# A change to a kernel

A Trainium2 kernel in Tile. Each change is traced through the code before it is run; then its result is given, and at the end why.

## The kernel

This version passes the check below. Parts that the changes do not touch are left out, as marked.

~~~python
from contextlib import ExitStack
import concourse.bass as bass
import concourse.tile as tile
from concourse import mybir
from concourse.masks import make_identity
from concourse._compat import with_exitstack
F32 = mybir.dt.float32
BF16 = mybir.dt.bfloat16
I32 = mybir.dt.int32
U8 = mybir.dt.uint8
AF = mybir.ActivationFunctionType
ALU = mybir.AluOpType
AX = mybir.AxisListType
BIG = 2.0 ** 100
LN_EPS = 1e-5
COS_EPS = 1e-8
THRESHOLD = 0.1
SUM_MAX = 2.0 ** 60
class Weights:
    def __init__(self, nc, const, a):
        P, D, DH = 128, a["x"].shape[2], 64
        self.nc, self.const, self.a = nc, const, a
        self.ident = const.tile([P, P], F32, name="ident")
        make_identity(nc, self.ident)
        self.wm, self.bm = self.load_w("map_wT", "wm"), self.load_b("map_b", "bm")
        self.gt = const.tile([P, P], F32, name="gt")
        nc.vector.memset(self.gt, 0.0)
        for j in range(2):
            nc.scalar.dma_start(out=self.gt[j * DH:(j + 1) * DH, j * DH:(j + 1) * DH], in_=a["gcn_WT"])
        self.gb = const.tile([P, D // P], F32, name="gb")
        nc.scalar.dma_start(out=self.gb, in_=a["gcn_map_b"].rearrange("(c p) -> p c", p=P))
        self.ident_b = const.tile([P, P], BF16, name="ident_b")
        nc.vector.tensor_copy(self.ident_b, self.ident)
        self.ones = const.tile([P, DH], F32, name="ones")
        nc.vector.memset(self.ones, 1.0)
        self.blk32 = const.tile([P, 32], F32, name="blk32")
        nc.vector.memset(self.blk32, 0.0)
        self.sel = const.tile([P, 2, P], F32, name="sel")
        for j in range(2):
            nc.vector.memset(self.blk32[j * DH:(j + 1) * DH, j * 16:(j + 1) * 16], 1.0)
            for k in range(2):
                r = 32 * k + 16 * j
                nc.vector.tensor_add(self.sel[:, k, j * DH:(j + 1) * DH], self.ident[:, r:r + 1].to_broadcast([P, DH]),
                                     self.ident[:, r + DH:r + DH + 1].to_broadcast([P, DH]))
        self.wc = const.tile([P, D // P, D], F32, name="wc")
        self.bc = const.tile([P, D], F32, name="bc")
    def load_w(self, key, name):
        ap = self.a[key]
        t = self.const.tile([128, ap.shape[0] // 128, ap.shape[1]], F32, name=name)
        self.nc.gpsimd.dma_start(out=t, in_=ap.rearrange("(c p) f -> p c f", p=128))
        return t
    def load_seven(self, key, name):
        ap = self.a[key]
        half = ap.shape[0] // 2
        t = self.const.tile([128, 7, half // 128, half], F32, name=name)
        for n, (i, j) in enumerate(((0, 0), (1, 0), (1, 1), (0, 1))):
            block = ap[i * half:(i + 1) * half, j * half:(j + 1) * half]
            self.nc.gpsimd.dma_start(out=t[:, n], in_=block.rearrange("(c p) f -> p c f", p=128))
        return t
    def finish_seven(self, t):
        sub = self.nc.vector.tensor_sub
        sub(t[:, 5], t[:, 2], t[:, 3])
        sub(t[:, 3], t[:, 3], t[:, 0])
        sub(t[:, 4], t[:, 2], t[:, 3])
        sub(t[:, 6], t[:, 1], t[:, 4])
    def load_b(self, key, name):
        ap = self.a[key]
        t = self.const.tile([128, ap.shape[0] // 128], F32, name=name)
        self.nc.scalar.dma_start(out=t, in_=ap.rearrange("(c p) -> p c", p=128))
        return t
    def load_rest(self):
        self.wq, self.bq = self.load_seven("q_wT", "wq"), self.load_b("q_b", "bq")
        self.wk, self.bk = self.load_seven("k_wT", "wk"), self.load_b("k_b", "bk")
        self.wv1 = self.load_w("Wv", "wv1")
        self.wq1, self.wk1 = self.load_w("Wq", "wq1"), self.load_w("Wk", "wk1")
        self.wo1 = self.load_w("Wo", "wo1")
        bo = self.a["bo"]
        self.bo_b = self.const.tile([128, bo.shape[0]], F32, name="bo_b")
        self.nc.gpsimd.dma_start(out=self.bo_b, in_=bass.AP(tensor=bo.tensor, offset=bo.offset,
                                                            ap=[[0, 128], [1, bo.shape[0]]]))
    def load_folded(self, gws):
        gw = self.a["gcn_map_w"].rearrange("(c p) f -> p c f", p=128)
        for k, t in enumerate(gws):
            self.nc.gpsimd.dma_start(out=t, in_=gw[:, 2 * k:2 * k + 2, :])
    def fold(self, gws, gbb, bank):
        nc, P = self.nc, 128
        NKC = self.wc.shape[1]
        nc.vector.tensor_copy(gbb, self.gb[:, :, None].to_broadcast([P, NKC, P]))
        p = bank("p_bc", [P, NKC * P])
        for k in range(NKC):
            nc.tensor.matmul(p[:, k * P:(k + 1) * P], gbb[:, k, :], self.gt, start=True, stop=True)
        nc.vector.tensor_copy(self.bc, p)
        for c in range(NKC):
            p = bank(f"p_wc{c}", [P, NKC * P])
            for k in range(NKC):
                nc.tensor.matmul(p[:, k * P:(k + 1) * P], gws[k // 2][:, k % 2, c * P:(c + 1) * P], self.gt,
                                 start=True, stop=True)
            nc.vector.tensor_copy(self.wc[:, c, :], p)
@with_exitstack
def fast_path(ctx, tc, a, w, chk, out):
    nc = tc.nc
    x, adj = a["x"], a["adj"]
    B, S, D = x.shape
    P, DH = 128, 64
    H0, NKC = D // DH, D // P
    INNER = a["Wq"].shape[1]
    NIC = INNER // P
    NT = S // P
    SCALE = DH ** -0.5
    io = ctx.enter_context(tc.tile_pool(name="io", bufs=4))
    sb2 = ctx.enter_context(tc.tile_pool(name="sb2", bufs=2))
    sb1 = ctx.enter_context(tc.tile_pool(name="sb1", bufs=1))
    small = ctx.enter_context(tc.tile_pool(name="small", bufs=4))
    ring = ctx.enter_context(tc.tile_pool(name="ring", bufs=8, space=bass.MemoryType.PSUM))
# ... lines 115 to 117 left out
    def bank(name, shape=(P, 2, S), dtype=F32):
        return ring.tile(list(shape), dtype, tag="bank", name=name)
    class Graph:
        pass
    def load(i):
        g = Graph()
        g.i, g.last, g.e, g.d = i, i == B - 1, {}, {}
        g.xs = io.tile([P, NT, D], F32, tag="xs", name=f"xs{i}")
        nc.sync.dma_start(out=g.xs, in_=x_t[i])
        g.ad = io.tile([P, NT, S], U8, tag="ad", name=f"ad{i}", bufs=3)
        nc.sync.dma_start(out=g.ad, in_=adj_t[i])
        return g
    def moments(g, tag):
        st = small.tile([P, NT, 6], F32, tag="st", name=f"st{tag}")
        g.mv = small.tile([P, NT, 2], F32, tag="mv", name=f"mv{tag}")
        for t in range(NT):
            nc.vector.bn_stats(st[:, t, :], g.xs[:, t, :])
            nc.vector.bn_aggr(g.mv[:, t, :], st[:, t, :])
        g.rs = small.tile([P, NT], F32, tag="rs", name=f"rs{tag}")
        nc.vector.tensor_scalar_add(g.rs, g.mv[:, :, 1], LN_EPS)
    def deviations(g):
        nc.scalar.activation(g.rs, g.rs, AF.Sqrt)
        nc.vector.reciprocal(g.rs, g.rs)
    def normalized(g, tag):
        g.xn = []
        for t in range(NT):
            xn = sb2.tile([P, D], F32, tag="xn", name=f"xn{tag}_{t}")
            nc.vector.tensor_scalar(xn, g.xs[:, t, :], g.mv[:, t, 0:1], g.rs[:, t:t + 1],
                                    op0=ALU.subtract, op1=ALU.mult)
            g.xn.append(xn)
    def turned(g, tag):
        hT = sb2.tile([P, NKC, S], F32, tag="hT", name=f"hT{tag}")
        for t, xn in enumerate(g.xn):
            p = bank(f"p_t{tag}_{t}", [P, NKC, P])
            for c in range(NKC):
                nc.tensor.transpose(p[:, c, :], xn[:, c * P:(c + 1) * P], w.ident)
            nc.scalar.activation(hT[:, :, t * P:(t + 1) * P], p, AF.Relu)
        return hT
    def features_first(wt, src, ms, name):
        p = bank(name)
        nk = wt.shape[1]
        for n, m in enumerate(ms):
            for c in range(nk):
                nc.tensor.matmul(p[:, n, :], wt[:, c, m * P:(m + 1) * P], src[:, c, :],
                                 start=(c == 0), stop=(c == nk - 1))
        return p
    HC = NKC // 2
    def left_factors(src, name):
        a = [src[:, HC * k:HC * (k + 1), t * P:(t + 1) * P] for t in range(2) for k in range(2)]
        ss = sb1.tile([P, 4, HC, P], F32, tag="ss", name=f"ss{name}")
        nc.gpsimd.tensor_add(ss[:, 0], a[2], a[3])
        nc.gpsimd.tensor_sub(ss[:, 1], ss[:, 0], a[0])
        nc.gpsimd.tensor_sub(ss[:, 2], a[0], a[2])
        nc.gpsimd.tensor_sub(ss[:, 3], a[1], ss[:, 1])
        return a + [ss[:, k] for k in range(4)]
    def seven_products(left, wt, bias, dst, name):
        a11, a12, a21, a22, s1, s2, s3, s4 = left
        opened = set()
        def product(p, region, block, src):
            for f in range(HC):
                for c in range(HC):
                    nc.tensor.matmul(region[:, f, :], wt[:, block, c, f * P:(f + 1) * P], src[:, c, :],
                                     start=p not in opened, stop=True, skip_group_check=True)
                    opened.add(p)
        def biased(region, features, what):
            t = sb2.tile([P, HC, P], F32, tag=f"u{what}", name=f"u{what}{name}")
            for f in range(HC):
                m = HC * features + f
                nc.scalar.activation(t[:, f, :], region[:, f, :], AF.Identity, bias=bias[:, m:m + 1])
            return t
        def out(tokens, features, x, y):
            nc.vector.tensor_add(dst[:, HC * features:HC * (features + 1), tokens * P:(tokens + 1) * P], x, y)
        p24 = bank(f"{name}_24", [P, 2, HC, P])
        product("24", p24[:, 0], 1, a12)
        product("24", p24[:, 1], 6, a22)
        p2 = biased(p24[:, 0], 0, 2)
        p4 = biased(p24[:, 1], 0, 4)
        yield
        pz = bank(f"{name}_z", [P, HC, P])
        product("z", pz, 0, a11)
        out(0, 0, pz, p2)
        p53 = bank(f"{name}_53", [P, 2, HC, P])
        product("53", p53[:, 0], 3, s1)
        product("53", p53[:, 1], 2, s4)
        p5 = biased(p53[:, 0], 1, 5)
        yield
        product("z", pz, 4, s2)
        u4 = sb2.tile([P, HC, P], F32, tag="uu", name=f"uu{name}")
        nc.vector.tensor_add(u4, pz, p5)
        out(0, 1, p53[:, 1], u4)
        yield
        product("z", pz, 5, s3)
        out(1, 1, pz, p5)
        out(1, 0, pz, p4)
    def edges(g):
        g.adb = sb1.tile([P, NT, S], BF16, tag="adb", name=f"adb{g.i}")
        nc.gpsimd.tensor_copy(g.adb, g.ad)
        g.keep = small.tile([P, NT], F32, tag="keep", name=f"keep{g.i}")
        nc.gpsimd.tensor_scalar(g.keep, g.ad[:, :, 0], -1.0, 1.0, op0=ALU.mult, op1=ALU.add)
    def masks(g):
        pa = bank(f"p_a{g.i}", [P, NT, S], BF16)
        for j in range(NT):
            for t in range(NT):
                nc.tensor.transpose(pa[:, j, t * P:(t + 1) * P], g.adb[:, t, j * P:(j + 1) * P], w.ident_b)
        g.mask0 = sb2.tile([P, NT * S], BF16, tag="mask0", name=f"mask0_{g.i}")
        g.mask1 = sb2.tile([P, NT * S], BF16, tag="mask1", name=f"mask1_{g.i}", bufs=3)
        paf = pa.rearrange("p j q -> p (j q)")
        nc.scalar.copy(g.mask1, paf)
        nc.scalar.activation(g.mask0, paf, AF.Copy, scale=-1.0, bias=1.0)
    def mapped(g):
        g.mT = sb1.tile([P, NKC, S], F32, tag="mT", name=f"mT{g.i}")
        g.sq = []
        for n in range(NKC // 2):
            p = features_first(w.wm, g.hT, (2 * n, 2 * n + 1), f"p_m{g.i}_{n}")
            for m in (2 * n, 2 * n + 1):
                nc.vector.tensor_scalar_add(g.mT[:, m, :], p[:, m - 2 * n, :], w.bm[:, m:m + 1])
            sq = sb2.tile([P, 2, S], F32, tag="sq", name=f"sq{g.i}_{n}")
            nc.scalar.activation(sq, g.mT[:, 2 * n:2 * n + 2, :], AF.Square)
            g.sq.append(sq)
        g.left = left_factors(g.mT, f"q{g.i}")
    def messages(g, t):
        if t == 0:
            g.sem = sb2.tile([P, NT, D], F32, tag="sem", name=f"sem{g.i}")
        p = bank(f"p_s{g.i}_{t}", [P, D])
        for c in range(NKC):
            nc.tensor.matmul(p, g.hT[:, c, t * P:(t + 1) * P], w.wc[:, c, :], start=(c == 0), stop=(c == NKC - 1))
        nc.vector.tensor_add(g.sem[:, t, :], p, w.bc)
    def norms(g):
        p = bank(f"p_n{g.i}", [P, S])
        for c in range(NKC):
            nc.tensor.matmul(p[32 * c:32 * (c + 1), :], w.blk32, g.sq[c // 2][:, c % 2, :], start=True, stop=True)
        return p
    def lengths(g, p):
        g.rn = sb1.tile([P, S], F32, tag="rn", name=f"rn{g.i}")
        nc.vector.tensor_scalar_max(g.rn, p, COS_EPS * COS_EPS)
    def spread(g):
        ps = [bank(f"p_b{g.i}_{h}") for h in range(2)]
        for k in range(2):
            for h in range(2):
                r = slice(h * DH, (h + 1) * DH)
                nc.tensor.matmul(ps[h][:, k, :], w.sel[r, k, :], g.rn[r, :], start=True, stop=True)
        g.nT = sb1.tile([P, NKC, S], F32, tag="nT", name=f"nT{g.i}")
        for h in range(2):
            c = slice(2 * h, 2 * h + 2)
            nc.vector.tensor_mul(g.nT[:, c, :], g.mT[:, c, :], ps[h])
    def queries(g):
        g.qT = sb1.tile([P, NKC, S], F32, tag="qT", name=f"qT{g.i}")
        return seven_products(g.left, w.wq, w.bq, g.qT, f"p_q{g.i}")
    def keys(g):
        g.kT = sb1.tile([P, NKC, S], F32, tag="kT", name=f"kT{g.i}")
        return seven_products(g.left, w.wk, w.bk, g.kT, f"p_k{g.i}")
    def products(rows, cols, c, name):
        ps = [bank(f"{name}_{s}", [P, NT, S]) for s in range(2)]
        for j in range(NT):
            for s in range(2):
                h = slice(s * DH, (s + 1) * DH)
                nc.tensor.matmul(ps[s][:, j, :], rows[h, c, j * P:(j + 1) * P], cols[h, c, :], start=True, stop=True)
        return ps
    def exps(ps, mask, name):
        e = sb2.tile([P, 2, NT * S], F32, tag="e", name=f"e{name}", bufs=6)
        for s, p in enumerate(ps):
            nc.scalar.activation(e[:, s, :], p.rearrange("p j q -> p (j q)"), AF.Exp, scale=SCALE)
        nc.vector.tensor_mul(e, e, mask[:, None, :].to_broadcast([P, 2, NT * S]))
        return e
    def far(ps, e):
        for s, p in enumerate(ps):
            nc.vector.scalar_tensor_tensor(e[:, s, :], p.rearrange("p j q -> p (j q)"), THRESHOLD, e[:, s, :],
                                           op0=ALU.is_gt, op1=ALU.mult)
    def halves(e, name):
        d = sb2.tile([P, 2, S], F32, tag="d", name=f"d{name}", bufs=6)
        nc.gpsimd.tensor_add(d, e[:, :, :S], e[:, :, S:])
        return d
    def weighed(av, n, vs, q, h0):
        for j in range(NT):
            for s in range(2):
                nc.tensor.matmul(av[s * DH:(s + 1) * DH, n, :], vs[:, j, (h0 + s) * DH:(h0 + s + 1) * DH],
                                 q[:, s, j * S:(j + 1) * S], start=(j == 0), stop=(j == NT - 1))
    def far_off(g, c, co):
        far(co, g.e[c])
        if not g.last:
            for j in range(NT):
                nc.gpsimd.tensor_add(g.d[c], g.d[c], g.e[c][:, :, j * S:(j + 1) * S])
    def values(g, n):
        av = bank(f"av{g.i}_{n}")
        for c in (2 * n, 2 * n + 1):
            weighed(av, c - 2 * n, g.sem, g.e[c], 2 * c)
        nc.scalar.activation(g.avs[:, 2 * n:2 * n + 2, :], av, AF.Relu)
    def sums(g):
        sm = bank(f"sm{g.i}")
        for n in range(2):
            for k in range(4):
                c, s = 2 * n + k // 2, k % 2
                parts = [g.d[c][:, s, :]]
                if g.last:
                    parts += [g.e[c][:, s, j * S:(j + 1) * S] for j in range(NT)]
                for m, part in enumerate(parts):
                    nc.tensor.matmul(sm[32 * k:32 * (k + 1), n, :], w.ones[:, :32], part,
                                     start=(m == 0), stop=(m == len(parts) - 1))
        nc.scalar.activation(g.sms, sm, AF.Copy, accum_out=chk[:, g.i, 0:1])
    def sums_back(g):
        rt = bank(f"rt{g.i}", [P, NT, 2, P])
        for t in range(NT):
            for n in range(2):
                nc.tensor.transpose(rt[:, t, n, :], g.sms[:, n, t * P:(t + 1) * P], w.ident)
        r = small.tile([P, NT * H0], F32, tag="r", name=f"r{g.i}")
        nc.vector.reciprocal(r, rt.rearrange("p t n (k r) -> p (t n k) r", r=32)[:, :, 0])
        rc = small.tile([P, NT * H0], F32, tag="rc", name=f"rc{g.i}")
        nc.scalar.activation(rc, r, AF.Copy, accum_out=chk[:, g.i, 1:2])
        g.rk = small.tile([P, NT, H0], F32, tag="rk", name=f"rk{g.i}")
        for t in range(NT):
            nc.vector.tensor_scalar_mul(g.rk[:, t, :], r[:, t * H0:(t + 1) * H0], g.keep[:, t:t + 1])
    def heads_back(g):
        for t in range(NT):
            p = bank(f"p_l{g.i}_{t}", [P, NKC, P])
            for c in range(NKC):
                nc.tensor.transpose(p[:, c, :], g.avs[:, c, t * P:(t + 1) * P], w.ident)
            o = sb2.tile([P, H0, DH], F32, tag="o", name=f"o{g.i}_{t}")
            nc.vector.tensor_mul(o, p.rearrange("p c (h d) -> p (c h) d", d=DH),
                                 g.rk[:, t, :, None].to_broadcast([P, H0, DH]))
            nc.gpsimd.tensor_add(g.xs[:, t, :], g.xs[:, t, :], o.rearrange("p h d -> p (h d)"))
    def values1(b):
        av = bank(f"av1_{b.i}")
        for c in range(NIC):
            weighed(av, c, b.v, b.e1[c], 2 * c)
        b.avs1 = sb1.tile([P, NIC, S], F32, tag="avs1", name=f"avs1_{b.i}")
        nc.scalar.copy(b.avs1, av)
    def sums1(b):
        zb = bank(f"zb{b.i}")
        for c in range(NIC):
            for s in range(2):
                parts = [b.e1[c][:, s, j * S:(j + 1) * S] for j in range(NT)] if b.last else [b.d1[c][:, s, :]]
                for m, part in enumerate(parts):
                    nc.tensor.matmul(zb[s * DH:(s + 1) * DH, c, :], w.ones, part,
                                     start=(m == 0), stop=(m == len(parts) - 1))
        b.z = sb1.tile([P, NIC, S], F32, tag="z", name=f"z{b.i}")
        nc.scalar.activation(b.z, zb, AF.Copy, accum_out=chk[:, b.i, 2:3])
    def divided(b):
        rz = b.rz = sb1.tile([P, NIC, S], F32, tag="rz", name=f"rz{b.i}")
        nc.vector.reciprocal(rz, b.z)
        b.oT = sb1.tile([P, NIC, S], F32, tag="oT", name=f"oT{b.i}")
        nc.vector.tensor_mul(b.oT, b.avs1, rz)
    def result(b, t):
        p = bank(f"p_o{b.i}_{t}", [P, D])
        for c in range(NIC):
            nc.tensor.matmul(p, b.oT[:, c, t * P:(t + 1) * P], w.wo1[:, c, :], start=(c == 0), stop=(c == NIC - 1))
        nc.vector.tensor_add(b.xs[:, t, :], p, b.xs[:, t, :])
    def period(i):
        g = graphs.get(i) if i < B else None
        b, nx, n2 = graphs.get(i - 1), graphs.get(i + 1), graphs.get(i + 2)
        if g:
            spread(g)
            for c in range(NKC):
                g.e[c] = exps(products(g.kT, g.qT, c, f"sc0_{i}_{c}"), g.mask0, f"0_{i}_{c}")
                g.d[c] = halves(g.e[c], f"0_{i}_{c}")
        if nx:
            mapped(nx)
        co, sc = {}, {}
# ... lines 375 to 381 left out
        if b:
            b.e1 = [exps(sc[k], b.mask1, f"1_{b.i}_{k}") for k in range(NIC)]
# ... lines 384 to 388 left out
        if nx:
            messages(nx, 0)
            q = queries(nx)
            for _ in range(3):
                next(q)
            messages(nx, 1)
            next(q, None)
# ... lines 396 to 402 left out
        if g:
            g.avs = sb1.tile([P, NKC, S], F32, tag="wide", name=f"avs{i}")
            g.sms = sb1.tile([P, 2, S], F32, tag="sms", name=f"sms{i}")
# ... lines 406 to 412 left out
        if b:
            nc.scalar.activation(b.z, b.rz, AF.Copy, accum_out=chk[:, b.i, 3:4])
# ... lines 415 to 432 left out
        if b:
# ... lines 434 to 442 left out
        if nx:
            next(k, None)
# ... lines 445 to 447 left out
        if g:
            g.v = sb1.tile([P, NT, INNER], F32, tag="v", name=f"v{i}")
# ... lines 450 to 455 left out
            g.q1T = sb1.tile([P, NIC, S], F32, tag="q1T", name=f"q1T{i}")
            g.k1T = sb1.tile([P, NIC, S], F32, tag="k1T", name=f"k1T{i}")
            nc.scalar.copy(g.q1T, features_first(w.wq1, hT, range(NIC), f"p_q1{i}"))
            nc.scalar.copy(g.k1T, features_first(w.wk1, hT, range(NIC), f"p_k1{i}"))
        if n2:
            masks(n2)
            n2.hT = turned(n2, f"0_{n2.i}")
    with tc.manual_schedule():
        graphs = {0: load(0)}
        gws = [sb2.tile([P, 2, D], F32, tag="e", name=f"gw{k}", bufs=6) for k in range(2)]
# ... lines 466 to 468 left out
        def first(n):
            edges(graphs[n])
            moments(graphs[n], f"0_{n}")
            deviations(graphs[n])
            normalized(graphs[n], f"0_{n}")
            masks(graphs[n])
            graphs[n].hT = turned(graphs[n], f"0_{n}")
        first(0)
        g = graphs[0]
        mapped(g)
        w.fold(gws, sb2.tile([P, NKC, P], F32, tag="o", name="gbb"), bank)
        for t in (w.wq, w.wk):
            w.finish_seven(t)
# ... lines 482 to 485 left out
        messages(g, 0)
        messages(g, 1)
        q, k = queries(g), keys(g)
        for step in (q, k) * 4:
            next(step, None)
# ... lines 491 to 495 left out
def general_path(ctx, tc, a, w, out):
    nc = tc.nc
    x, adj = a["x"], a["adj"]
    B, S, D = x.shape
    P, DH = 128, 64
    H0, NKC = D // DH, D // P
    INNER = a["Wq"].shape[1]
    H1, NIC = INNER // DH, INNER // P
    NT = S // P
    SCALE = DH ** -0.5
    one = ctx.enter_context(tc.tile_pool(name="gone", bufs=1))
    wq = one.tile([P, NKC, D], F32, tag="gwq", name="gwq")
    nc.sync.dma_start(out=wq, in_=a["q_wT"].rearrange("(c p) f -> p c f", p=P))
    wk = one.tile([P, NKC, D], F32, tag="gwk", name="gwk")
    nc.sync.dma_start(out=wk, in_=a["k_wT"].rearrange("(c p) f -> p c f", p=P))
    two = ctx.enter_context(tc.tile_pool(name="gtwo", bufs=2))
    small = ctx.enter_context(tc.tile_pool(name="gsmall", bufs=4))
    ps2 = ctx.enter_context(tc.tile_pool(name="gps2", bufs=2, space=bass.MemoryType.PSUM))
    ps1 = ctx.enter_context(tc.tile_pool(name="gps1", bufs=4, space=bass.MemoryType.PSUM))
    blk = one.tile([P, P], F32, tag="gblk", name="gblk")
# ... lines 516 to 521 left out
    def bank(name, shape):
        return ps1.tile(shape, F32, tag="gbank", name=name)
    def norm_relu_T(xs, tag):
        hT = one.tile([P, NKC, S], F32, tag="ghT", name=f"ghT{tag}")
        for t in range(NT):
            st = small.tile([P, 6], F32, tag="gst", name=f"gst{tag}_{t}")
            mv = small.tile([P, 2], F32, tag="gmv", name=f"gmv{tag}_{t}")
            rs = small.tile([P, 1], F32, tag="grs", name=f"grs{tag}_{t}")
# ... lines 530 to 534 left out
            xn = two.tile([P, D], F32, tag="gxn", name=f"gxn{tag}_{t}")
# ... lines 536 to 540 left out
        return hT
    def features_first(wt, src, m, name):
        p = bank(name, [P, S])
        nk = wt.shape[1]
        for c in range(nk):
            nc.tensor.matmul(p, wt[:, c, m * P:(m + 1) * P], src[:, c, :], start=(c == 0), stop=(c == nk - 1))
        return p
    def tokens_first(wt, src, t, name):
        nk, width = wt.shape[1], wt.shape[2]
        p = bank(name, [P, width])
        for c in range(nk):
            nc.tensor.matmul(p, src[:, c, t * P:(t + 1) * P], wt[:, c, :], start=(c == 0), stop=(c == nk - 1))
        return p
    def exp_scores(neg, qT, kT, t, c0, name, sums=None):
        sc = ps2.tile([P, 2, 2, S], F32, tag="gsc", name=f"gsc{name}")
# ... lines 556 to 562 left out
        mx = small.tile([P, 2, 2], F32, tag="gmx", name=f"gmx{name}")
        nc.vector.tensor_reduce(mx, sc, AX.X, ALU.max)
        nc.vector.tensor_scalar_mul(mx, mx, -SCALE)
        e = two.tile([P, 2, 2, S], F32, tag="ge", name=f"ge{name}")
# ... lines 567 to 572 left out
    def mix(e, v, h0, name):
        eT = two.tile([P, 2, 2, NT, P], F32, tag="geT", name=f"geT{name}")
# ... lines 575 to 588 left out
    with tc.For_i(0, B) as b:
        xs = one.tile([P, NT, D], F32, tag="gxs", name="gxs")
        nc.sync.dma_start(out=xs, in_=x_t[:, bass.ds(b * NT, NT), :])
        ad = one.tile([P, NT, S], U8, tag="gad", name="gad")
        nc.sync.dma_start(out=ad, in_=adj_t[:, bass.ds(b * NT, NT), :])
        neg0 = one.tile([P, NT, S], BF16, tag="gneg0", name="gneg0")
        nc.gpsimd.tensor_scalar(neg0, ad, -BIG, 0.0, op0=ALU.mult, op1=ALU.add)
        neg1 = one.tile([P, NT, S], BF16, tag="gneg1", name="gneg1")
        nc.gpsimd.tensor_scalar(neg1, ad, -1.0, BIG, op0=ALU.add, op1=ALU.mult)
        keep = one.tile([P, NT], F32, tag="gkeep", name="gkeep")
        nc.gpsimd.tensor_scalar(keep, ad[:, :, 0], -1.0, 1.0, op0=ALU.mult, op1=ALU.add)
        hT = norm_relu_T(xs, "0")
        mT = one.tile([P, NKC, S], F32, tag="gmT", name="gmT")
        nT = one.tile([P, NKC, S], F32, tag="gnT", name="gnT")
        for m in range(NKC):
            p = features_first(w.wm, hT, m, f"gp_m{m}")
            nc.vector.tensor_scalar_add(mT[:, m, :], p, w.bm[:, m:m + 1])
        sem = one.tile([P, NT, H0, DH + 1], F32, tag="gsem", name="gsem")
        nc.gpsimd.memset(sem[:, :, :, DH:], 1.0)
        for t in range(NT):
            p = tokens_first(w.wc, hT, t, f"gp_s{t}")
            nc.vector.tensor_add(sem[:, t, :, :DH], p.rearrange("p (h d) -> p h d", d=DH),
                                 w.bc.rearrange("p (h d) -> p h d", d=DH))
        for m in range(NKC):
            sq = two.tile([P, S], F32, tag="gsq", name=f"gsq{m}")
# ... lines 614 to 616 left out
            rn = two.tile([P, S], F32, tag="grn", name=f"grn{m}")
# ... lines 618 to 621 left out
        qT = one.tile([P, NKC, S], F32, tag="gqT", name="gqT")
        kT = one.tile([P, NKC, S], F32, tag="gkT", name="gkT")
# ... lines 624 to 628 left out
        for t in range(NT):
            for g in range(H0 // 4):
                name = f"0_{t}_{g}"
                zs = small.tile([P, 4], F32, tag="gzs", name=f"gzs{name}")
                e = exp_scores(neg0, qT, kT, t, 2 * g, name, sums=zs)
                co = ps2.tile([P, 2, 2, S], F32, tag="gsc", name=f"gco{name}")
# ... lines 635 to 641 left out
                r = small.tile([P, 4], F32, tag="gr", name=f"gr{name}")
# ... lines 643 to 645 left out
                o = two.tile([P, 4, DH], F32, tag="go", name=f"go{name}")
# ... lines 647 to 650 left out
        hT = norm_relu_T(xs, "1")
        for t in range(NT):
            nc.gpsimd.tensor_add(xs[:, t, :], xs[:, t, :], w.bo_b)
        q1T = one.tile([P, NIC, S], F32, tag="gq1T", name="gq1T")
        k1T = one.tile([P, NIC, S], F32, tag="gk1T", name="gk1T")
# ... lines 656 to 658 left out
        v = one.tile([P, NT, H1, DH + 1], F32, tag="gv", name="gv")
# ... lines 660 to 663 left out
        for t in range(NT):
# ... lines 665 to 667 left out
            r = small.tile([P, 4], F32, tag="gr", name=f"gr{name}")
            nc.vector.reciprocal(r, av[:, :, DH])
            o = two.tile([P, 4, DH], F32, tag="go", name=f"go{name}")
# ... lines 671 to 675 left out
            oT = two.tile([P, NIC, P], F32, tag="goT", name=f"goT{name}")
# ... lines 677 to 680 left out
            y = two.tile([P, D], F32, tag="gy", name=f"gy{name}")
# ... lines 682 to 704 left out
):
# ... lines 706 to 708 left out
    P = 128
    const = ctx.enter_context(tc.tile_pool(name="const", bufs=1))
    w = Weights(nc, const, a)
    B = x.shape[0]
    chk = const.tile([P, B, 4], F32, name="chk")
    nc.vector.memset(chk, 0.0)
    fast_path(tc, a, w, chk, out)
    bad = const.tile([1, 1], I32, name="bad")
    with tc.tile_pool(name="fps", bufs=1, space=bass.MemoryType.PSUM) as psum:
        nc.vector.tensor_single_scalar(chk, chk, SUM_MAX, op=ALU.is_le)
        ok = const.tile([P, 1], F32, name="ok")
        nc.vector.tensor_reduce(ok, chk, AX.XY, ALU.min)
        p = psum.tile([1, P], F32, name="p_ok")
        nc.tensor.transpose(p, ok, w.ident)
        low = const.tile([1, 1], F32, name="low")
# ... lines 724 to 727 left out
_INS = ["x", "adj", "L0_gnn_map_w", "L0_gnn_map_b", "L0_gnn_q_w", "L0_gnn_q_b", "L0_gnn_k_w", "L0_gnn_k_b",
        "L0_gnn_gcn_map_w", "L0_gnn_gcn_map_b", "L0_gnn_gcn_W", "L1_gnn_Wq", "L1_gnn_Wk", "L1_gnn_Wv",
        "L1_gnn_Wo", "L1_gnn_bo"]
_TRANSPOSED = {"L0_gnn_map_w", "L0_gnn_q_w", "L0_gnn_k_w", "L0_gnn_gcn_W"}
def kernel(**inputs):
# ... lines 733 to 739 left out
    for name in _INS:
# ... lines 741 to 743 left out
        args.append(nc.dram_tensor(f"in_{name}_dram", a.shape, _mybir.dt.from_np(a.dtype), kind="ExternalInput").ap())
    o = nc.dram_tensor("out_0_dram", inputs["x"].shape, _mybir.dt.float32, kind="ExternalOutput").ap()
# ... lines 746 to 750 left out
~~~

## The check

Each version is built for the chip and then run in the instruction-level simulator with its race detector on. The run must end, and the outputs must be finite and agree with the reference within bounds. A version can fail by a data race, a semaphore race, a deadlock, NaN or inf, wrong values, a read of memory that it has not written, or a refusal by the build. The simulator fills memory that was never written with NaN and refuses most reads of bytes that still belong to an earlier tile. Tile gives a tile its slot at its first write; tiles of one tag take their slots in the order in which the code first writes them, while other ready work may be reordered; a deadlock over slots is found when the kernel is built.

## Change 1, to the kernel above

~~~diff
--- before.py
+++ after.py
@@ -17,12 +17,13 @@
 THRESHOLD = 0.1
 SUM_MAX = 2.0 ** 60
 class Weights:
+    BLOCKS = ((0, 0), (1, 0), (1, 1), (0, 1))
     def __init__(self, nc, const, a):
         P, D, DH = 128, a["x"].shape[2], 64
         self.nc, self.const, self.a = nc, const, a
         self.ident = const.tile([P, P], F32, name="ident")
         make_identity(nc, self.ident)
-        self.wm, self.bm = self.load_w("map_wT", "wm"), self.load_b("map_b", "bm")
+        self.wm, self.bm = self.load_seven("map_wT", "wm"), self.load_b("map_b", "bm")
         self.gt = const.tile([P, P], F32, name="gt")
         nc.vector.memset(self.gt, 0.0)
         for j in range(2):
@@ -42,7 +43,11 @@
                 r = 32 * k + 16 * j
                 nc.vector.tensor_add(self.sel[:, k, j * DH:(j + 1) * DH], self.ident[:, r:r + 1].to_broadcast([P, DH]),
                                      self.ident[:, r + DH:r + DH + 1].to_broadcast([P, DH]))
-        self.wc = const.tile([P, D // P, D], F32, name="wc")
+        self.two = const.tile([P, 2, 32], F32, name="two")
+        nc.vector.memset(self.two, 0.0)
+        for n in range(2):
+            nc.vector.memset(self.two[:, n, n:n + 1], 1.0)
+        self.wc = const.tile([P, 7, D // P // 2, D // 2], F32, name="wc")
         self.bc = const.tile([P, D], F32, name="bc")
     def load_w(self, key, name):
         ap = self.a[key]
@@ -53,7 +58,7 @@
         ap = self.a[key]
         half = ap.shape[0] // 2
         t = self.const.tile([128, 7, half // 128, half], F32, name=name)
-        for n, (i, j) in enumerate(((0, 0), (1, 0), (1, 1), (0, 1))):
+        for n, (i, j) in enumerate(self.BLOCKS):
             block = ap[i * half:(i + 1) * half, j * half:(j + 1) * half]
             self.nc.gpsimd.dma_start(out=t[:, n], in_=block.rearrange("(c p) f -> p c f", p=128))
         return t
@@ -82,20 +87,28 @@
         gw = self.a["gcn_map_w"].rearrange("(c p) f -> p c f", p=128)
         for k, t in enumerate(gws):
             self.nc.gpsimd.dma_start(out=t, in_=gw[:, 2 * k:2 * k + 2, :])
-    def fold(self, gws, gbb, bank):
+    def fold(self, gws, bank, put):
         nc, P = self.nc, 128
-        NKC = self.wc.shape[1]
+        NKC = self.gb.shape[1]
+        for c in range(NKC):
+            p = bank(f"p_wc{c}", [P, NKC * P])
+            for k in range(NKC):
+                nc.tensor.matmul(p[:, k * P:(k + 1) * P], gws[k // 2][:, k % 2, c * P:(c + 1) * P], self.gt,
+                                 start=True, stop=True)
+            put(c, p)
+    def fold_bias(self, gbb, bank):
+        nc, P = self.nc, 128
+        NKC = self.gb.shape[1]
         nc.vector.tensor_copy(gbb, self.gb[:, :, None].to_broadcast([P, NKC, P]))
         p = bank("p_bc", [P, NKC * P])
         for k in range(NKC):
             nc.tensor.matmul(p[:, k * P:(k + 1) * P], gbb[:, k, :], self.gt, start=True, stop=True)
         nc.vector.tensor_copy(self.bc, p)
-        for c in range(NKC):
-            p = bank(f"p_wc{c}", [P, NKC * P])
-            for k in range(NKC):
-                nc.tensor.matmul(p[:, k * P:(k + 1) * P], gws[k // 2][:, k % 2, c * P:(c + 1) * P], self.gt,
-                                 start=True, stop=True)
-            nc.vector.tensor_copy(self.wc[:, c, :], p)
+    def put_seven(self, c, p):
+        i, k = divmod(c, self.wc.shape[2])
+        half = self.wc.shape[3]
+        for j in range(2):
+            self.nc.vector.tensor_copy(self.wc[:, self.BLOCKS.index((i, j)), k, :], p[:, j * half:(j + 1) * half])
 @with_exitstack
 def fast_path(ctx, tc, a, w, chk, out):
     nc = tc.nc
@@ -146,7 +159,7 @@
                                     op0=ALU.subtract, op1=ALU.mult)
             g.xn.append(xn)
     def turned(g, tag):
-        hT = sb2.tile([P, NKC, S], F32, tag="hT", name=f"hT{tag}")
+        hT = sb1.tile([P, NKC, S], F32, tag="hT", name=f"hT{tag}")
         for t, xn in enumerate(g.xn):
             p = bank(f"p_t{tag}_{t}", [P, NKC, P])
             for c in range(NKC):
@@ -162,90 +175,91 @@
                                  start=(c == 0), stop=(c == nk - 1))
         return p
     HC = NKC // 2
-    def left_factors(src, name):
+    def left_factors(src, tag, name):
         a = [src[:, HC * k:HC * (k + 1), t * P:(t + 1) * P] for t in range(2) for k in range(2)]
-        ss = sb1.tile([P, 4, HC, P], F32, tag="ss", name=f"ss{name}")
+        ss = sb1.tile([P, 4, HC, P], F32, tag=tag, name=f"{tag}{name}")
         nc.gpsimd.tensor_add(ss[:, 0], a[2], a[3])
         nc.gpsimd.tensor_sub(ss[:, 1], ss[:, 0], a[0])
         nc.gpsimd.tensor_sub(ss[:, 2], a[0], a[2])
         nc.gpsimd.tensor_sub(ss[:, 3], a[1], ss[:, 1])
         return a + [ss[:, k] for k in range(4)]
-    def seven_products(left, wt, bias, dst, name):
+    def seven_products(left, wt, bias, dst, name, tokens_first=False):
         a11, a12, a21, a22, s1, s2, s3, s4 = left
         opened = set()
         def product(p, region, block, src):
-            for f in range(HC):
-                for c in range(HC):
+            for c in range(HC):
+                if tokens_first:
+                    nc.tensor.matmul(region, src[:, c, :], wt[:, block, c, :],
+                                     start=p not in opened, stop=True, skip_group_check=True)
+                    opened.add(p)
+                    continue
+                for f in range(HC):
                     nc.tensor.matmul(region[:, f, :], wt[:, block, c, f * P:(f + 1) * P], src[:, c, :],
                                      start=p not in opened, stop=True, skip_group_check=True)
                     opened.add(p)
+        shape = [P, HC * P] if tokens_first else [P, HC, P]
         def biased(region, features, what):
-            t = sb2.tile([P, HC, P], F32, tag=f"u{what}", name=f"u{what}{name}")
+            t = sb2.tile(shape, F32, tag=f"u{what}", name=f"u{what}{name}")
+            if tokens_first:
+                nc.vector.tensor_add(t, region, bias[:, features * HC * P:(features + 1) * HC * P])
+                return t
             for f in range(HC):
                 m = HC * features + f
                 nc.scalar.activation(t[:, f, :], region[:, f, :], AF.Identity, bias=bias[:, m:m + 1])
             return t
         def out(tokens, features, x, y):
-            nc.vector.tensor_add(dst[:, HC * features:HC * (features + 1), tokens * P:(tokens + 1) * P], x, y)
-        p24 = bank(f"{name}_24", [P, 2, HC, P])
+            if tokens_first:
+                d = dst[:, tokens, HC * P * features:HC * P * (features + 1)]
+            else:
+                d = dst[:, HC * features:HC * (features + 1), tokens * P:(tokens + 1) * P]
+            nc.vector.tensor_add(d, x, y)
+        p24 = bank(f"{name}_24", [P, 2] + shape[1:])
         product("24", p24[:, 0], 1, a12)
         product("24", p24[:, 1], 6, a22)
         p2 = biased(p24[:, 0], 0, 2)
         p4 = biased(p24[:, 1], 0, 4)
         yield
-        pz = bank(f"{name}_z", [P, HC, P])
+        pz = bank(f"{name}_z", shape)
         product("z", pz, 0, a11)
         out(0, 0, pz, p2)
-        p53 = bank(f"{name}_53", [P, 2, HC, P])
+        p53 = bank(f"{name}_53", [P, 2] + shape[1:])
         product("53", p53[:, 0], 3, s1)
         product("53", p53[:, 1], 2, s4)
         p5 = biased(p53[:, 0], 1, 5)
         yield
         product("z", pz, 4, s2)
-        u4 = sb2.tile([P, HC, P], F32, tag="uu", name=f"uu{name}")
+        u4 = sb2.tile(shape, F32, tag="uu", name=f"uu{name}")
         nc.vector.tensor_add(u4, pz, p5)
         out(0, 1, p53[:, 1], u4)
         yield
         product("z", pz, 5, s3)
         out(1, 1, pz, p5)
         out(1, 0, pz, p4)
+        yield
     def edges(g):
-        g.adb = sb1.tile([P, NT, S], BF16, tag="adb", name=f"adb{g.i}")
-        nc.gpsimd.tensor_copy(g.adb, g.ad)
+        adb = sb1.tile([P, NT, S], BF16, tag="adb", name=f"adb{g.i}")
+        nc.gpsimd.tensor_scalar(adb, g.ad, -1.0, 1.0, op0=ALU.mult, op1=ALU.add)
         g.keep = small.tile([P, NT], F32, tag="keep", name=f"keep{g.i}")
-        nc.gpsimd.tensor_scalar(g.keep, g.ad[:, :, 0], -1.0, 1.0, op0=ALU.mult, op1=ALU.add)
-    def masks(g):
-        pa = bank(f"p_a{g.i}", [P, NT, S], BF16)
-        for j in range(NT):
-            for t in range(NT):
-                nc.tensor.transpose(pa[:, j, t * P:(t + 1) * P], g.adb[:, t, j * P:(j + 1) * P], w.ident_b)
-        g.mask0 = sb2.tile([P, NT * S], BF16, tag="mask0", name=f"mask0_{g.i}")
-        g.mask1 = sb2.tile([P, NT * S], BF16, tag="mask1", name=f"mask1_{g.i}", bufs=3)
-        paf = pa.rearrange("p j q -> p (j q)")
-        nc.scalar.copy(g.mask1, paf)
-        nc.scalar.activation(g.mask0, paf, AF.Copy, scale=-1.0, bias=1.0)
+        nc.gpsimd.tensor_copy(g.keep, adb[:, :, 0])
+        g.mask = sb2.tile([P, NT, S], BF16, tag="mask", name=f"mask{g.i}", bufs=3)
+        for t in range(NT):
+            nc.sync.dma_start_transpose(out=g.mask[:, :, t * P:(t + 1) * P], in_=adb[:, t, :])
     def mapped(g):
         g.mT = sb1.tile([P, NKC, S], F32, tag="mT", name=f"mT{g.i}")
-        g.sq = []
-        for n in range(NKC // 2):
-            p = features_first(w.wm, g.hT, (2 * n, 2 * n + 1), f"p_m{g.i}_{n}")
-            for m in (2 * n, 2 * n + 1):
-                nc.vector.tensor_scalar_add(g.mT[:, m, :], p[:, m - 2 * n, :], w.bm[:, m:m + 1])
-            sq = sb2.tile([P, 2, S], F32, tag="sq", name=f"sq{g.i}_{n}")
-            nc.scalar.activation(sq, g.mT[:, 2 * n:2 * n + 2, :], AF.Square)
-            g.sq.append(sq)
-        g.left = left_factors(g.mT, f"q{g.i}")
-    def messages(g, t):
-        if t == 0:
-            g.sem = sb2.tile([P, NT, D], F32, tag="sem", name=f"sem{g.i}")
-        p = bank(f"p_s{g.i}_{t}", [P, D])
-        for c in range(NKC):
-            nc.tensor.matmul(p, g.hT[:, c, t * P:(t + 1) * P], w.wc[:, c, :], start=(c == 0), stop=(c == NKC - 1))
-        nc.vector.tensor_add(g.sem[:, t, :], p, w.bc)
+        return seven_products(g.left_h, w.wm, w.bm, g.mT, f"p_m{g.i}")
+    def squares(g):
+        g.sq = sb1.tile([P, NKC, S], F32, tag="sq", name=f"sq{g.i}")
+        for n in range(2):
+            c = slice(2 * n, 2 * n + 2)
+            nc.scalar.activation(g.sq[:, c, :], g.mT[:, c, :], AF.Square)
+        g.left_m = left_factors(g.mT, "sm", g.i)
+    def messages(g):
+        g.sem = sb2.tile([P, NT, D], F32, tag="sem", name=f"sem{g.i}")
+        return seven_products(g.left_h, w.wc, w.bc, g.sem, f"p_s{g.i}", tokens_first=True)
     def norms(g):
         p = bank(f"p_n{g.i}", [P, S])
         for c in range(NKC):
-            nc.tensor.matmul(p[32 * c:32 * (c + 1), :], w.blk32, g.sq[c // 2][:, c % 2, :], start=True, stop=True)
+            nc.tensor.matmul(p[32 * c:32 * (c + 1), :], w.blk32, g.sq[:, c, :], start=True, stop=True)
         return p
     def lengths(g, p):
         g.rn = sb1.tile([P, S], F32, tag="rn", name=f"rn{g.i}")
@@ -262,10 +276,10 @@
             nc.vector.tensor_mul(g.nT[:, c, :], g.mT[:, c, :], ps[h])
     def queries(g):
         g.qT = sb1.tile([P, NKC, S], F32, tag="qT", name=f"qT{g.i}")
-        return seven_products(g.left, w.wq, w.bq, g.qT, f"p_q{g.i}")
+        return seven_products(g.left_m, w.wq, w.bq, g.qT, f"p_q{g.i}")
     def keys(g):
         g.kT = sb1.tile([P, NKC, S], F32, tag="kT", name=f"kT{g.i}")
-        return seven_products(g.left, w.wk, w.bk, g.kT, f"p_k{g.i}")
+        return seven_products(g.left_m, w.wk, w.bk, g.kT, f"p_k{g.i}")
     def products(rows, cols, c, name):
         ps = [bank(f"{name}_{s}", [P, NT, S]) for s in range(2)]
         for j in range(NT):
@@ -273,12 +287,17 @@
                 h = slice(s * DH, (s + 1) * DH)
                 nc.tensor.matmul(ps[s][:, j, :], rows[h, c, j * P:(j + 1) * P], cols[h, c, :], start=True, stop=True)
         return ps
-    def exps(ps, mask, name):
+    def exps(ps, name):
         e = sb2.tile([P, 2, NT * S], F32, tag="e", name=f"e{name}", bufs=6)
         for s, p in enumerate(ps):
             nc.scalar.activation(e[:, s, :], p.rearrange("p j q -> p (j q)"), AF.Exp, scale=SCALE)
-        nc.vector.tensor_mul(e, e, mask[:, None, :].to_broadcast([P, 2, NT * S]))
         return e
+    def masked(e, mask, edges):
+        m = mask.rearrange("p j q -> p (j q)")[:, None, :].to_broadcast([P, 2, NT * S])
+        if edges:
+            nc.vector.scalar_tensor_tensor(e, m, 0.5, e, op0=ALU.is_lt, op1=ALU.mult)
+        else:
+            nc.vector.tensor_mul(e, e, m)
     def far(ps, e):
         for s, p in enumerate(ps):
             nc.vector.scalar_tensor_tensor(e[:, s, :], p.rearrange("p j q -> p (j q)"), THRESHOLD, e[:, s, :],
@@ -303,7 +322,7 @@
             weighed(av, c - 2 * n, g.sem, g.e[c], 2 * c)
         nc.scalar.activation(g.avs[:, 2 * n:2 * n + 2, :], av, AF.Relu)
     def sums(g):
-        sm = bank(f"sm{g.i}")
+        sm = bank(f"sm{g.i}", [P, S])
         for n in range(2):
             for k in range(4):
                 c, s = 2 * n + k // 2, k % 2
@@ -311,27 +330,26 @@
                 if g.last:
                     parts += [g.e[c][:, s, j * S:(j + 1) * S] for j in range(NT)]
                 for m, part in enumerate(parts):
-                    nc.tensor.matmul(sm[32 * k:32 * (k + 1), n, :], w.ones[:, :32], part,
-                                     start=(m == 0), stop=(m == len(parts) - 1))
+                    nc.tensor.matmul(sm[32 * k:32 * (k + 1), :], w.two[:, n, :], part,
+                                     start=(n == 0 and m == 0), stop=(n == 1 and m == len(parts) - 1))
         nc.scalar.activation(g.sms, sm, AF.Copy, accum_out=chk[:, g.i, 0:1])
     def sums_back(g):
-        rt = bank(f"rt{g.i}", [P, NT, 2, P])
-        for t in range(NT):
-            for n in range(2):
-                nc.tensor.transpose(rt[:, t, n, :], g.sms[:, n, t * P:(t + 1) * P], w.ident)
-        r = small.tile([P, NT * H0], F32, tag="r", name=f"r{g.i}")
-        nc.vector.reciprocal(r, rt.rearrange("p t n (k r) -> p (t n k) r", r=32)[:, :, 0])
-        rc = small.tile([P, NT * H0], F32, tag="rc", name=f"rc{g.i}")
+        rt = bank(f"rt{g.i}", [P, NT, P])
+        for t in range(NT):
+            nc.tensor.transpose(rt[:, t, :], g.sms[:, t * P:(t + 1) * P], w.ident)
+        r = small.tile([P, NT, 2, 4], F32, tag="r", name=f"r{g.i}")
+        nc.vector.reciprocal(r, rt.rearrange("p t (k n) -> p t n k", n=32)[:, :, :2, :])
+        rc = small.tile([P, NT, 2, 4], F32, tag="rc", name=f"rc{g.i}")
         nc.scalar.activation(rc, r, AF.Copy, accum_out=chk[:, g.i, 1:2])
         g.rk = small.tile([P, NT, H0], F32, tag="rk", name=f"rk{g.i}")
         for t in range(NT):
-            nc.vector.tensor_scalar_mul(g.rk[:, t, :], r[:, t * H0:(t + 1) * H0], g.keep[:, t:t + 1])
+            nc.vector.tensor_scalar_mul(g.rk[:, t, :], r[:, t].rearrange("p n k -> p (n k)"), g.keep[:, t:t + 1])
     def heads_back(g):
         for t in range(NT):
             p = bank(f"p_l{g.i}_{t}", [P, NKC, P])
             for c in range(NKC):
                 nc.tensor.transpose(p[:, c, :], g.avs[:, c, t * P:(t + 1) * P], w.ident)
-            o = sb2.tile([P, H0, DH], F32, tag="o", name=f"o{g.i}_{t}")
+            o = sb2.tile([P, H0, DH], F32, tag="xn", name=f"o{g.i}_{t}")
             nc.vector.tensor_mul(o, p.rearrange("p c (h d) -> p (c h) d", d=DH),
                                  g.rk[:, t, :, None].to_broadcast([P, H0, DH]))
             nc.gpsimd.tensor_add(g.xs[:, t, :], g.xs[:, t, :], o.rearrange("p h d -> p (h d)"))
@@ -352,25 +370,35 @@
         b.z = sb1.tile([P, NIC, S], F32, tag="z", name=f"z{b.i}")
         nc.scalar.activation(b.z, zb, AF.Copy, accum_out=chk[:, b.i, 2:3])
     def divided(b):
-        rz = b.rz = sb1.tile([P, NIC, S], F32, tag="rz", name=f"rz{b.i}")
-        nc.vector.reciprocal(rz, b.z)
-        b.oT = sb1.tile([P, NIC, S], F32, tag="oT", name=f"oT{b.i}")
-        nc.vector.tensor_mul(b.oT, b.avs1, rz)
+        nc.vector.reciprocal(b.z, b.z)
+        nc.vector.tensor_mul(b.avs1, b.avs1, b.z)
     def result(b, t):
         p = bank(f"p_o{b.i}_{t}", [P, D])
         for c in range(NIC):
-            nc.tensor.matmul(p, b.oT[:, c, t * P:(t + 1) * P], w.wo1[:, c, :], start=(c == 0), stop=(c == NIC - 1))
+            nc.tensor.matmul(p, b.avs1[:, c, t * P:(t + 1) * P], w.wo1[:, c, :], start=(c == 0), stop=(c == NIC - 1))
         nc.vector.tensor_add(b.xs[:, t, :], p, b.xs[:, t, :])
     def period(i):
         g = graphs.get(i) if i < B else None
         b, nx, n2 = graphs.get(i - 1), graphs.get(i + 1), graphs.get(i + 2)
+        def off_edges(cs):
+            for c in cs if g else ():
+                masked(g.e[c], g.mask, edges=False)
+                g.d[c] = halves(g.e[c], f"0_{i}_{c}")
         if g:
             spread(g)
             for c in range(NKC):
-                g.e[c] = exps(products(g.kT, g.qT, c, f"sc0_{i}_{c}"), g.mask0, f"0_{i}_{c}")
-                g.d[c] = halves(g.e[c], f"0_{i}_{c}")
+                g.e[c] = exps(products(g.kT, g.qT, c, f"sc0_{i}_{c}"), f"0_{i}_{c}")
+        off_edges(range(NKC - 1))
         if nx:
-            mapped(nx)
+            m, s = mapped(nx), messages(nx)
+            next(m)
+            next(m)
+        off_edges([NKC - 1])
+        if nx:
+            next(m)
+            next(s)
+            next(m)
+            squares(nx)
         co, sc = {}, {}
         for c in range(NKC):
             if g:
@@ -380,19 +408,19 @@
             if g and c < 2:
                 far_off(g, c, co[c])
         if b:
-            b.e1 = [exps(sc[k], b.mask1, f"1_{b.i}_{k}") for k in range(NIC)]
+            b.e1 = [exps(sc[k], f"1_{b.i}_{k}") for k in range(NIC)]
+            for k in range(NIC):
+                masked(b.e1[k], b.mask, edges=True)
             if not b.last:
                 b.d1 = [halves(b.e1[k], f"1_{b.i}_{k}") for k in range(NIC)]
         if g:
             far_off(g, 2, co[2])
             far_off(g, 3, co[3])
         if nx:
-            messages(nx, 0)
+            next(s)
             q = queries(nx)
-            for _ in range(3):
-                next(q)
-            messages(nx, 1)
-            next(q, None)
+            for step in (q, q, s, q, s, q):
+                next(step)
         if n2:
             edges(n2)
             moments(n2, f"0_{n2.i}")
@@ -402,7 +430,7 @@
             divided(b)
         if g:
             g.avs = sb1.tile([P, NKC, S], F32, tag="wide", name=f"avs{i}")
-            g.sms = sb1.tile([P, 2, S], F32, tag="sms", name=f"sms{i}")
+            g.sms = sb1.tile([P, S], F32, tag="sms", name=f"sms{i}")
             values(g, 0)
             values(g, 1)
             sums(g)
@@ -411,7 +439,7 @@
             k = keys(nx)
             next(k)
         if b:
-            nc.scalar.activation(b.z, b.rz, AF.Copy, accum_out=chk[:, b.i, 3:4])
+            nc.scalar.activation(b.z, b.z, AF.Copy, accum_out=chk[:, b.i, 3:4])
         if g:
             sums_back(g)
             heads_back(g)
@@ -430,6 +458,7 @@
             normalized(g, f"1_{i}")
         if nx:
             nc.scalar.activation(nx.rn, nx.rn, AF.Sqrt)
+        nc.scalar.activation(spare, spare, AF.Exp)
         if b:
             for t in range(NT):
                 result(b, t)
@@ -441,7 +470,7 @@
             for t in range(NT):
                 nc.gpsimd.tensor_add(g.xs[:, t, :], g.xs[:, t, :], w.bo_b)
         if nx:
-            next(k, None)
+            next(k)
             nc.vector.reciprocal(nx.rn, nx.rn)
         if n2:
             normalized(n2, f"0_{n2.i}")
@@ -458,9 +487,13 @@
             nc.scalar.copy(g.q1T, features_first(w.wq1, hT, range(NIC), f"p_q1{i}"))
             nc.scalar.copy(g.k1T, features_first(w.wk1, hT, range(NIC), f"p_k1{i}"))
         if n2:
-            masks(n2)
-            n2.hT = turned(n2, f"0_{n2.i}")
+            normal_input(n2)
+    def normal_input(g):
+        g.hT = turned(g, f"0_{g.i}")
+        g.left_h = left_factors(g.hT, "sh", g.i)
     with tc.manual_schedule():
+        spare = small.tile([P, 1], F32, tag="spare", name="spare", bufs=1)
+        nc.vector.memset(spare, 0.0)
         graphs = {0: load(0)}
         gws = [sb2.tile([P, 2, D], F32, tag="e", name=f"gw{k}", bufs=6) for k in range(2)]
         w.load_folded(gws)
@@ -471,23 +504,28 @@
             moments(graphs[n], f"0_{n}")
             deviations(graphs[n])
             normalized(graphs[n], f"0_{n}")
-            masks(graphs[n])
-            graphs[n].hT = turned(graphs[n], f"0_{n}")
+            normal_input(graphs[n])
         first(0)
+        w.finish_seven(w.wm)
         g = graphs[0]
-        mapped(g)
-        w.fold(gws, sb2.tile([P, NKC, P], F32, tag="o", name="gbb"), bank)
-        for t in (w.wq, w.wk):
-            w.finish_seven(t)
+        m = mapped(g)
+        next(m)
+        next(m)
+        next(m)
+        w.fold(gws, bank, w.put_seven)
+        next(m)
+        squares(g)
+        w.fold_bias(sb2.tile([P, NKC, P], F32, tag="xn", name="gbb"), bank)
+        w.finish_seven(w.wc)
         p_n = norms(g)
         lengths(g, p_n)
         nc.scalar.activation(g.rn, g.rn, AF.Sqrt)
         nc.vector.reciprocal(g.rn, g.rn)
-        messages(g, 0)
-        messages(g, 1)
-        q, k = queries(g), keys(g)
-        for step in (q, k) * 4:
-            next(step, None)
+        for t in (w.wq, w.wk):
+            w.finish_seven(t)
+        q, k, s = queries(g), keys(g), messages(g)
+        for step in (s, q, k) * 4:
+            next(step)
         if B > 1:
             first(1)
         for i in range(B + 1):
@@ -506,6 +544,11 @@
     one = ctx.enter_context(tc.tile_pool(name="gone", bufs=1))
     wq = one.tile([P, NKC, D], F32, tag="gwq", name="gwq")
     nc.sync.dma_start(out=wq, in_=a["q_wT"].rearrange("(c p) f -> p c f", p=P))
+    wm = one.tile([P, NKC, D], F32, tag="gwm", name="gwm")
+    nc.sync.dma_start(out=wm, in_=a["map_wT"].rearrange("(c p) f -> p c f", p=P))
+    wc = one.tile([P, NKC, D], F32, tag="gwc", name="gwc")
+    gws = [one.tile([P, 2, D], F32, tag=f"ggw{k}", name=f"ggw{k}") for k in range(2)]
+    w.load_folded(gws)
     wk = one.tile([P, NKC, D], F32, tag="gwk", name="gwk")
     nc.sync.dma_start(out=wk, in_=a["k_wT"].rearrange("(c p) f -> p c f", p=P))
     two = ctx.enter_context(tc.tile_pool(name="gtwo", bufs=2))
@@ -586,6 +629,7 @@
                     nc.tensor.matmul(av[:, j, :], eT[:, s, i, k, :], v[:, k, h0 + j, :],
                                      start=(k == 0), stop=(k == NT - 1))
         return av
+    w.fold(gws, bank, lambda c, p: nc.vector.tensor_copy(wc[:, c, :], p))
     with tc.For_i(0, B) as b:
         xs = one.tile([P, NT, D], F32, tag="gxs", name="gxs")
         nc.sync.dma_start(out=xs, in_=x_t[:, bass.ds(b * NT, NT), :])
@@ -601,12 +645,12 @@
         mT = one.tile([P, NKC, S], F32, tag="gmT", name="gmT")
         nT = one.tile([P, NKC, S], F32, tag="gnT", name="gnT")
         for m in range(NKC):
-            p = features_first(w.wm, hT, m, f"gp_m{m}")
+            p = features_first(wm, hT, m, f"gp_m{m}")
             nc.vector.tensor_scalar_add(mT[:, m, :], p, w.bm[:, m:m + 1])
         sem = one.tile([P, NT, H0, DH + 1], F32, tag="gsem", name="gsem")
         nc.gpsimd.memset(sem[:, :, :, DH:], 1.0)
         for t in range(NT):
-            p = tokens_first(w.wc, hT, t, f"gp_s{t}")
+            p = tokens_first(wc, hT, t, f"gp_s{t}")
             nc.vector.tensor_add(sem[:, t, :, :DH], p.rearrange("p (h d) -> p h d", d=DH),
                                  w.bc.rearrange("p (h d) -> p h d", d=DH))
         for m in range(NKC):
~~~

### Trace

1. The diff in order.
   - `BLOCKS` becomes a class attribute. `wm` and `wc` become seven-block tiles, and `two` [128,2,32] is new.
   - `fold` takes a `put` callback. `fold_bias` and `put_seven` are new.
   - `hT` moves to one slot, and `left_factors` gets tags `sm` and `sh`.
   - `seven_products` gains `tokens_first`, a c-outer loop and a fourth `yield`.
   - `edges` builds 1-adj and DMA-transposes it into `mask` (3 slots).
   - `mapped` and `messages` become generators. `squares` is new, and `sq` has one slot.
   - `exps` is split from `masked`. `sums` and `sums_back` are packed into [128,S].
   - `o` and `gbb` take tag `xn`. `divided` works in place.
   - `period` is reordered, and `spare` with a repeated Exp is added.
   - The prologue interleaves `s, q, k`. The general path loads its own `wm` and folds its own `wc`.

2. Sizes. The bank [P,2,S] in F32 must fit 2 KiB, and the blocks are 128 tokens, so S=256 and NT=2. `HC*P` matches the half weight for D=512, so NKC=4 and HC=2. INNER=256 fits `zb`.

3. Do the seven blocks line up? `put_seven(c)` for c=0 gives (i,k)=(0,0), writing blocks 0 and 3. For c=2 it gives (1,0), writing blocks 1 and 2. `load_seven` places the same quarters, and `finish_seven(w.wc)` follows both folds, before `messages`. `finish_seven(w.wm)` precedes the first `next(m)`. This closes.

4. Do the accumulation flags survive the c-outer loop? The first product in bank 24 has start=True, which clears the whole bank's bits. f=1 at c=0 then meets clear bits and overwrites, and c=1 adds. The second region likewise overwrites first. The Trainium skill's PSUM page gives this as the idiom: first_mm only on the first matmul in that bank and quadrant. With tokens first, the region is [128,256], lhsT is [128,128] and rhs is [128,256], so the shapes agree. The add `out(0,1,p53[:,1],u4)` has one PSUM input.

5. Yield counts. In the prologue `m` takes 3+1 nexts, and `(s,q,k)*4` gives four each. In `period`, `m` takes 2+1+1, `s` takes 1+1+2 and `q` takes 4. The middle nexts of `k` are left out. No printed count reaches StopIteration.

6. The packed sums. `two[:,n,:]` has column n equal to 1, so row 32k+n holds the sum for head 4n+k. start is True only at n=0, m=0 per quadrant, and the quadrants are separate. `r` is ordered t,n,k, and flattening (n k) gives head 4n+k. Only rows 0 and 1 of each 32 are inverted, so the zeros are not reached. Closed.

7. Masks. `mask` = 1-adj transposed. Off-edge scores multiply by it, and edge scores use `is_lt 0.5`. Both transposes issue from SP, one stream. Input is bf16 and destination SBUF, as the skill's DMA page asks. Three slots hold i, i+1 and i+2, since b's last `masked` precedes `edges(n2)`.

8. Single-slot `hT`, `sh`, `sm`: in a period, nx's products from `hT` and `sh` end before the second-layer `turned`. Its readers precede `normal_input(n2)`. `k`'s visible last next precedes the next period's `squares`. Closed.

9. SBUF. Const is four seven-block weights at 14336 = 57344, plus second-layer weights 16384, `bc` and `bo_b` 4096, and smaller tiles about 3072: about 80900 B. Fast pools:
   - io 17920.
   - sb2 60416 (`xn` 4096, four u tags 8192, `mask` 3072, `sem` 8192, `e` 24576, `d` 12288).
   - sb1 50176 (nine 4096, three 1024, five 2048).
   - small about 1440.

   The sum is about 210850 B plus 16B for `chk`, against about 212800 B. It fits for B up to about 118; B is not printed.

10. Do the u tags hold three generators at once? They come from `sb2`, with `bufs=2`, and all three generators share u2, u4, u5 and uu. The old prologue ran two. The new one is `for step in (s, q, k) * 4`. Trip 1: s writes its u4 on VectorE (slot A), q writes its u4 on ScalarE (slot B), and k's u4 on ScalarE is third. A slot is freed by the last reader, `out(1, 0, pz, p4)`, in step 4. So k's p4 waits for s step 4, or for q step 4.

11. Is that wait satisfiable? Follow the queues in the code's order.
    - ScalarE: q p2, q p4, k p2, k p4, then q p5, k p5.
    - VectorE: s p2, s p4, s out00, s p5, q out00, k out00, s uu, s out01, q uu (reads q p5), and only later s out11, s out10.

    k p2 is fine: its u2 slot comes free at s out00, which needs only PE work. k p4 needs s out10 on VectorE. That sits behind q uu, which needs q p5 on ScalarE, which sits behind k p4. This is a cycle. q's u4 slot comes free still later.

12. Could another order break it? Only if q p5 were moved ahead of k p4 on ScalarE. The block is under `with tc.manual_schedule():`, whose hand interleaving indicates that code order is kept. The Trainium skill's PSUM page states that ScalarE and VectorE queues are strict FIFO, so the chip does not move it either. If the builder does reorder ready work there, the cycle opens; the printed lines do not settle this.

13. Do the period's interleavings share the fault? First m and s are open, two; m ends before q starts, so s and q are open, two. k starts after both end. Only the prologue exceeds the slots.

14. PSUM in the prologue: nine banks are named over eight slots, but the ninth can reuse s's bank 24, whose reads are s p2 and s p4. No second cycle arises there.

15. `spare`: memset 0, then `activation(spare, spare, AF.Exp)` once per period, unconditionally. The values run 1, 2.718, 15.15, about 3.8e6, then exp of that, which overflows fp32 to inf. This happens on the fifth period, so B of 4 or more yields inf on the way. Nothing resets it, though no output reads it. This is a fault in the run, after the build.

16. In-place `divided`: the reciprocal of `b.z` precedes the multiply, and the check copy later reads 1/z as before. The general path's `fold` reads `gws` loaded by `load_folded`, and `bc` is filled by `fold_bias`. Closed.

17. Weighing. Two faults stand. The slot cycle of u4 in the prologue is met first, at the build, if code order is kept. The growing `spare` is met in the run if the build passes and B is at least 4. The forecast is a deadlock over slots, with inf as the second possibility.

Verdict before the run: it deadlocks (chance of passing: 17 in 100).

### Result

The version deadlocked.

~~~text
DeadlockException: Deadlock detected!
Tile u4p_k0_350 (needed by I-351, InstActivation from kernel.py::208) is waiting for a slot of tag 'u4' of pool 'sb2' (bufs=2); all of that tag's slots are held by u4p_q0_335, u4p_s0_321.
If the tiles on a line above must be live at the same time, raise bufs= for their tag or give some of them another tag.
  line 790, in kernel: with _tile.TileContext(nc) as tc:
~~~

## Trying a fix

Steps 10 and 11 found this fault: `u4p_k0_350`, needed by I-351 on ScalarE, waits while `u4p_q0_335` and `u4p_s0_321` hold both slots of 'u4' in 'sb2'. A repair must end one generator before the third opens; running `s` first costs no space. Step 15's growing `spare` is mended too.

~~~diff
--- before.py
+++ after.py
@@ -459,5 +459,5 @@
         if nx:
             nc.scalar.activation(nx.rn, nx.rn, AF.Sqrt)
-        nc.scalar.activation(spare, spare, AF.Exp)
+        nc.scalar.activation(spare, spare, AF.Exp, scale=0.0)
         if b:
             for t in range(NT):
@@ -525,5 +525,5 @@
             w.finish_seven(t)
         q, k, s = queries(g), keys(g), messages(g)
-        for step in (s, q, k) * 4:
+        for step in (s,) * 4 + (q, k) * 4:
             next(step)
         if B > 1:
~~~

All of `s` now stands before `q` and `k`, so its `out(1, 0, pz, p4)` precedes q's work on VectorE, and k's u4 can take the slot of s without waiting on q p5. Each generator still gets four steps, and no tile is added. With `scale=0.0`, `spare` stays 1. What remains is whatever the deadlock hid: the DMA transpose of `adb` and the left-out steps of `k`. A pass is likelier than not. Chance of passing: 72 in 100.

The patched version passed the check.

The run confirms that the patch cures the fault: it takes away the three-way interleave in the prologue, so that `s` no longer alternates with `q` and `k` there. "A repair must end one generator before the third opens" is too strong: by the code, putting s's two step-four adds ahead of q's uu add on VectorE would also break the cycle; three slots for both u4 and u5 would break it too, but by step 9's sum they would not fit. The `scale=0.0` hunk was not tested alone, and the patched version was not run on a chip.

## Why change 1 failed

Rule, from the check's text on Tile's slots: a write that finds every slot of its tag taken waits for the last use of one of the tiles that hold them, and, where the engines keep the code order, as under `manual_schedule` here, closes a cycle if each of those last uses waits, through data, slots or the engines' queues, for the blocked write. Before the change, `messages` added straight from PSUM and used no u tags, so the prologue had only q and k open at once, one u4 tile each for two slots.

On a chip. The build stops while the instructions are being ordered, so no program exists and nothing reaches a chip.

The trace in hindsight. The forecast was right. Steps 10 and 11 decided it. Step 12 is false where it says "Only if q p5 were moved ahead of k p4": that move alone would not be enough, because k's own uu add also stands ahead of s's step four on VectorE and needs k's p5, which stands behind k's p4 on ScalarE. Moving both of s's step-four adds, `out(1, 1, pz, p5)` and `out(1, 0, pz, p4)`, ahead of q's uu add on VectorE would free a u5 and a u4 slot and break the cycle; moving the second alone would leave k's p5 waiting for a u5 slot in the same way. Its inference from `manual_schedule` was a guess; the result settles that no reordering opened the cycle. Step 8's second-layer `turned` rests on left-out lines. Step 15's growing `spare` recounts correctly (the fifth Exp overflows, so B of 4 or more), but no run reached it: the failing version stopped at the build, and the patched version has `scale=0.0`, which keeps the value at 1. Steps 15 and 17 call it a fault of the run, which is not shown.

To carry over. When a change makes another generator share rotating tags, count the generators open at once against `bufs`, then follow the last reader of the oldest tile through each engine's code order to see whether it stands behind the blocked write.
